# A change to a kernel

A Trainium2 kernel in raw Bass. Each change is traced through the code before it is run; then its result is given, and at the end why.

## The inputs

From the reference program:

~~~python
kernel_name = 'mk_adj_preln_d4_adj_64_9318b7'
~~~

The reference program's inputs, by name, type and shape:

~~~text
x: float32 [4096, 64]
adj: float32 [4096, 4096]
L0_gnn_t: float32 [1]
L1_gnn_W: float32 [2, 128, 64]
L2_gnn_weight: float32 [64, 64]
L2_gnn_bias: float32 [64]
L3_gnn_t: float32 [1]
L3_gnn_B: float32 [64, 64]
L3_gnn_W1: float32 [65, 256]
L3_gnn_b1: float32 [256]
L3_gnn_W2: float32 [256, 64]
L3_gnn_b2: float32 [64]
~~~

## The kernel

This version passes the check below. Parts that the changes do not touch are left out, as marked.

~~~python
from contextlib import ExitStack
import numpy as np
import concourse.bass as bass
from concourse import mybir
ALU = mybir.AluOpType
ACT = mybir.ActivationFunctionType
AX_X = mybir.AxisListType.X
F32 = mybir.dt.float32
F16 = mybir.dt.float16
BF16 = mybir.dt.bfloat16
U16 = mybir.dt.uint16
P = 128
N = 4096
D = 64
NT = N // P
W = 512
NC = N // W
TQ = 2
NQ = NT // TQ
BLK = TQ * W
CH = 4 * D
# ... lines 22 to 24 left out
L0, L1A, L1B, L2, L3 = range(5)
# ... lines 26 to 39 left out
def ch(p, c):
    return NC - 1 - c if p in (L1A, L2) else c
# ... lines 42 to 48 left out
LAND = 6
IN_SLOT = {}
LOADS = {(_p, _c): [] for _p in range(5) for _c in range(NC)}
def assign_slots():
    held = [None] * LAND
    uses = [[] for _ in range(LAND)]
    last = [-1] * LAND
    came = [0] * LAND
    for p in range(5):
        for c in range(NC):
            order = pair_order(p, c)
            here = [(p * NC + c) * PAIRS + i for i in range(PAIRS)]
            for slot in range(LAND):
                if held[slot] and held[slot][0] == ch(p, c):
                    i = order.index(held[slot][1])
                    last[slot] = here[i]
                    uses[slot].append((p, c, i))
                    IN_SLOT[p, c, i] = (slot, came[slot])
            for i, k in enumerate(order):
                if (ch(p, c), 2 * k) in CACHE_SLOT or (p, c, i) in IN_SLOT:
                    continue
                slot = last.index(min(last))
                came[slot] += 1
                LOADS[p, c].append((k, slot, tuple(uses[slot])))
                held[slot], uses[slot], last[slot] = (ch(p, c), k), [(p, c, i)], here[i]
                IN_SLOT[p, c, i] = (slot, came[slot])
assign_slots()
SCALE = 4096.0
NEIGH = 100
BIT = 128.0
L2_UNSCALE = 2.0 ** (127 - NEIGH) / SCALE
COLS = {}
_at = 0
for _name, _n in (("hop0", P), ("hop1", P), ("l2w", P), ("bT", P), ("w1t", 2),
                  ("b1", 2), ("t", 1), ("bias", D), ("ident", P), ("join", D), ("full", 1),
# ... lines 84 to 87 left out
LATE_FROM = COLS["w1"][0]
def sweep_no(p, c, i=NQ - 1):
    return NQ * (NC * SWEEPS.index(p) + c) + i
def nat_no(p, c, i=0):
    return {L0: c, L1A: 8 + c, L1B: 16 + 2 * c + i, L2: 32 + 2 * c + i, L3: 48 + c}[p]
def copied_no(p, c, i=0):
    return {L0: c, L1B: 8 + 2 * c + i}[p]
def tr_no(p, c):
    return {L0: c, L1B: 8 + c, L2: 16 + c}[p]
TOTALS = {L1A: (1, 2, 3, 4, 7, 9, 10, 11, 12, 15), L1B: (0, 5, 6, 8, 13, 14)}
def totals_at(p, c):
    return [b for b in range(NQ) if block_at(p, c, b) in TOTALS.get(p, ())]
def totalled_no(p, c, b):
    first, second = (TQ * len(TOTALS[k]) for k in (L1A, L1B))
    at = TQ * totals_at(p, c).index(b) + TQ
# ... lines 103 to 105 left out
def tanh_no(p, c):
    return {L1A: c, L1B: 8 + c}[p]
def row_no(p, c):
    return {L0: c, L1B: 8 + c, L2: 16 + c, L3: 24 + c}[p]
def rows_in_no(p, c):
    return {L1B: c, L3: 8 + c}[p]
# ... lines 112 to 114 left out
    return PRO_GROUPS + row_no(p, c)
MASKS = 8
LEAD = 6
LAG = 3
COUNTS_FIRST = {8 + _i: (2 * _i, 2 * _i + 1) for _i in range(7)}
COUNTS_FIRST[NQ - 1] = (NQ - 2,)
# ... lines 121 to 131 stand in the diff
def evac_no(c, b):
    on_dve = b in evac_on_dve(c)
    return sum((k in evac_on_dve(i)) == on_dve for i in range(c + 1) for k in range(b if i == c else NQ))
HT_PE = {L0: "turn", L1B: "turn", L2: 7}
HT_ACT = {L0: "turned", L1B: "turned", L2: 7}
ROWS_AT = 12
ROW_STAGES = {"rows": 4, "hidden": 2, "tanh0": 5, "tanh1": 6, "intra": 9}
ROW_STAGES_0 = {"rows": 11, "hidden": 9, "tanh0": 12, "tanh1": 13, "intra": 15}
STAGES_L0 = {0: 0, 1: 2, "part": 4, "stack": 6, 3: 7, 4: 9, "counts": 10, 5: 11, "weights": 12, 6: 13, 7: 15,
             "left": 16, "turn": 17, "turned": 17, "left out": 18, "hop": 19, "hopped": 20}
STAGES_L1A = {1: 2, "added": 4, "tanh": 6, "hop": 8, "hopped": 10}
STAGES_L2 = {0: 2, "join0": 4, "join1": 5, 4: 5, 5: 7, 6: 10, 7: 13, 8: 15}
STAGES_L1B = {1: 3, "added": 5, "tanh": 6, 3: 7, 4: 8, 5: 10, "turn": 12, "turned": 13, 6: 14, 8: 15}
QUICK = {L1A: {0: 0, 1: 1, 3: 1, 4: 1, 5: 1, 6: 2, 7: 5, "turn": 10, "turned": 10, "hop": 11, "hopped": 12, "part": 13,
# ... lines 146 to 152 stand in the diff
ROWS_KEPT = {6: 5, 8: 4, 9: 6, 10: 3, 12: 2, 14: 1}
LEFT_L1A = {"counts": 2, "weights": 3, "left": 5, "left out": 7}
SUM_STAGES = {"sums": 3, "result": 7, "store": 11}
def stages_after(p, c, b, before, before2):
    def at_block(stages, e):
        return [(k, e) for k, at in stages.items() if at == b]
    if p != L0 and c == 0:
        found = at_block({k: at - NQ for k, at in STAGES_L0.items()}, before2) if p == L1A else []
# ... lines 161 to 163 left out
        return found + at_block({"rows": ROWS_AT}, (p, c)) if p == L1B else found
    if p == L3:
        return at_block(SUM_STAGES, before) + at_block(ROW_STAGES, (p, c))
    if p == L1B:
        return at_block(STAGES_L1B, before) + at_block({"rows": ROWS_AT}, (p, c))
    stages = {L0: STAGES_L0, L1A: STAGES_L1A, L2: STAGES_L2}[p]
    found = at_block({k: at - NQ for k, at in stages.items()}, before2) if before2 else []
# ... lines 171 to 187 left out
def gnn_kernel(nc, x_in, adj_in, left_in_d, wts_in, tri_in, out):
    x1_d = nc.dram_tensor("x1_rows", (P, NT * D), F32, kind="Internal").ap()
    x3_d = nc.dram_tensor("x3_rows", (P, NT * D), F32, kind="Internal").ap()
    left_d = nc.dram_tensor("left_weights", (NC, NT, W), U16, kind="Internal").ap()
    hT_d = nc.dram_tensor("rows_transposed", (NC, P, 2 * P), F32, kind="Internal").ap()
    counts_d = nc.dram_tensor("counts", (NC, NT, W), BF16, kind="Internal").ap()
    rows_from = {L1B: x1_d, L3: x3_d}
    rows_to = {L0: x1_d, L2: x3_d, L3: out}
    with ExitStack() as ctx:
# ... lines 197 to 204 left out
        X = [sb(f"X{i}", [P, NT * D], F32) for i in range(2)]
        uS = sb("uS", [P, MASKS * BLK], BF16)
        wS = sb("wS", [P, WRING * BLK], F16)
        wts = sb("wts", [P, LATE_FROM], F32)
        triA = sb("triA", [P, P], BF16)
        later = sb("later", [P, P], BF16)
        lowS = sb("lowS", [NT, 2 * W], U16)
        countS = sb("countS", [2 * NT, W], BF16)
        accS = sb("accS", [P, W], F32)
        rowsT = sb("rowsT", [P, 2 * P], F32)
        natS = sb("natS", [P, CH], F32)
        xin = sb("xin", [P, CH], F32)
        zS = sb("zS", [P, CH], F32)
        tS = sb("tS", [P, CH], F32)
        hS = sb("hS", [P, CH], F32)
        rowsum = sb("rowsum", [P, NT], F32)
# ... lines 221 to 225 left out
        def totals(c):
            return uS[:, :].bitcast(F32)[:, c * W:(c + 1) * W]
        Z = wS[:, :].bitcast(F32)
        loS = later[0:NT, :].bitcast(F16)
        loadjS = lowS[:, :].bitcast(F32)
        partS = rowsT[:, :].bitcast(BF16)
        lomostS = partS[0:NT, :].bitcast(U16)
        loweightS = countS[NT:2 * NT, :].bitcast(U16)
        late_wts = wS[:, :].bitcast(F32)[:, 2 * W:2 * W + NCOLS - LATE_FROM]
        hidS = uS[:, :].bitcast(F32)[:, 0:2 * W]
        sideS = uS[:, :].bitcast(F32)[:, 2 * W:2 * W + 2 * CH]
# ... lines 237 to 240 left out
        x_all = X[1][:, :]
        pro_stats = tri_f[:, 2 * P:2 * P + 4 * NT]
        def pro_stat(k, g, n=1):
            return pro_stats[:, k * NT + g * 8:k * NT + (g + n) * 8]
        def pro_group(t, g, n=1):
            return t[:, g * 8 * D:(g + n) * 8 * D]
# ... lines 247 to 253 stand in the diff
        x_first_in, x_rest_in = sem("x_first_in"), sem("x_rest_in")
        swept = sem("swept")
        totalled, folded = sem("totalled"), sem("folded")
        sums_done, rowsum_ready = sem("sums_done"), sem("rowsum_ready")
        acc_evac = sem("acc_evac")
        nat_done, nat_evac, copy_used = sem("nat_done"), sem("nat_evac"), sem("copy_used")
        tr_done, tr_evac = sem("tr_done"), sem("tr_evac")
# ... lines 261 to 280 left out
        left_rows = sem("left_rows")
# ... lines 282 to 287 left out
        def wt(name, lo=0, hi=None, rows=(0, P)):
            a, b = COLS[name]
            of, at = (wts, 0) if a < LATE_FROM else (late_wts, LATE_FROM)
            return of[rows[0]:rows[1], a + lo - at:(b if hi is None else a + hi) - at]
        part_sums = wt("hop0")
        def tile(x, t):
            return x[:, t * D:(t + 1) * D]
        def chunk(x, c):
            return x[:, c * CH:(c + 1) * CH]
        def halves(c, lo):
            v = X[1][:, c * CH:(c + 1) * CH].bitcast(F16).rearrange("p (t w) -> p t w", w=2 * D)
            return v[:, :, lo:lo + D]
        def tile16(t):
            return X[1][:, t * D:(t + 1) * D].bitcast(F16)
        def block_of(p, c, b):
            what = (ch(p, c), block_at(p, c, b))
# ... lines 304 to 308 left out
        def wait_landed(eng, p, c, b, first=False):
            k, q = ch(p, c), block_at(p, c, b)
# ... lines 311 to 313 left out
            elif p == L0 or first:
                i = cached_pairs(k).index(q // 2)
                eng.wait_ge(cached_in[i], 16 * (cached_before(k, i) + 1))
        def masks(b):
            return uS[:, (b % MASKS) * BLK:(b % MASKS + 1) * BLK]
        def weights(b):
            return wS[:, (b % WRING) * BLK:(b % WRING + 1) * BLK]
        def left_weights(c):
            return lowS[:, (c % 2) * W:(c % 2 + 1) * W]
        def rows_t(j):
# ... lines 324 to 341 stand in the diff
            return col.rearrange("p (t o) -> p t o", o=1).to_broadcast([P, col.shape[1], D])
        def over_tiles(name):
            return wt(name).rearrange("p (o d) -> p o d", o=1).to_broadcast([P, 4, D])
        def weights_out(eng, ops, c, b):
            n = NQ * c + b
            eng.wait_ge(tri_done, n + 1)
            if n >= WRING:
                eng.wait_ge(w_used, n - WRING + 1)
# ... lines 350 to 356 stand in the diff
            else:
                ops.activation(w, of, ACT.Relu).then_inc(w_ready, 1)
        def counts_of(g):
            c, k = g // PAIRS, pair_order(L2, g // PAIRS)[g % PAIRS]
            at = (2 * g) % MASKS * BLK
            return (uS[LAST:P, at:at + 2 * BLK].rearrange("o (t w) -> o t w", w=W),
                    counts_d[ch(L2, c), 4 * k:4 * k + 4, :].rearrange("(o t) w -> o t w", o=1))
        def rows_load(eng, p, c):
            made = {L1B: L0, L3: L2}[p]
            if p == L3 and c:
                eng.wait_ge(side_ready, c)
            elif p == L3 or c:
                eng.wait_ge(copy_used, copied_no(L1B, NC - 1 if p == L3 else c - 1) + 1)
            eng.wait_ge(rows_out, 16 * (rows_out_no(made, ch(made, ch(p, c))) + 1))
            eng.dma_start(xin[:, :], chunk(rows_from[p], ch(p, c))).then_inc(rows_in, 16)
        def rows_store(eng, p, c):
            if p == L0:
                eng.wait_ge(rows_ready, c + 1)
            else:
                eng.wait_ge(nat_evac, nat_no(p, c) + 1)
            eng.dma_start(chunk(rows_to[p], ch(p, c)), zS[:, :]).then_inc(rows_out, 16)
        block = ctx.enter_context(nc.Block())
        @block.sync
        def _(sp):
            sp.dma_start(pro_group(x_all, 0), pro_group(x_in, 0)).then_inc(x_first_in, 16)
            sp.dma_start(pro_group(x_all, 1, PRO_GROUPS - 1), pro_group(x_in, 1, PRO_GROUPS - 1)).then_inc(x_rest_in, 16)
            sp.dma_start(wts[:, :], wts_in[:, 0:LATE_FROM]).then_inc(wts_in_s, 16)
            sp.dma_start(tri_f[:, 0:2 * P], tri_in).then_inc(tri_in_s, 16)
            def counts_for(g):
                sp.wait_ge(folded, 4 * g + 4)
                sp.dma_start(*counts_of(g)).then_inc(counts_in[g % (MASKS // 2)], 16)
            def left_adjacency(c):
                if c:
                    sp.wait_ge(left_made, c)
                sp.dma_start(loadjS, left_in_d[:, c * W:(c + 1) * W]).then_inc(left_adj, 16)
            def left_over(c):
                if c >= 2:
                    sp.wait_ge(weighed, c - 1)
# ... lines 395 to 402 stand in the diff
            def rows_back(c):
                sp.wait_ge(hT_out, 16 * (ch(L2, c) + 1))
                if c < 3:
                    sp.wait_ge(w_used, NQ * NC - WRING + c % 2 + 1)
                else:
                    sp.wait_ge(hidden_done, c - 1)
                sp.dma_start(hidden_rows(c), hT_d[c]).then_inc(hT_in[c % 2], 16)
# ... lines 410 to 421 left out
            def step(p, c, before, before2):
                if p == L1B and c >= NC - 3:
                    if c == NC - 3:
                        sp.wait_ge(counts_out, 16 * NC)
                    counts_for(c - NC + 3)
                if p == L2 and c == 0:
                    sp.wait_ge(left_out, 16 * NC)
# ... lines 429 to 431 left out
                if p == L3 and c == 0:
                    rows_store(sp, L2, NC - 2)
# ... lines 434 to 444 left out
                for j, (k, slot, uses) in enumerate(LOADS[p, c]):
                    load(p, c, k)
                    if p == L1B and c >= 3 and j == 1:
# ... lines 448 to 450 left out
                    if p == L2 and c >= 2 and j == 3:
                        rows_store(sp, L2, c - 2)
# ... lines 453 to 457 left out
                if (p, c) == (L3, 0):
                    sp.wait_ge(w_used, NQ * NC)
                    sp.dma_start(late_wts, wts_in[:, LATE_FROM:NCOLS]).then_inc(late_wts_in, 16)
                    rows_back(1)
                    rows_back(2)
            def rows_of(p, c, k):
                at = (ch(p, c) * PAIRS + k) * P
                return adj_in[at:at + P, :]
            def keep_pair(c, k):
                i = cached_pairs(c).index(k)
                at = CACHE_SLOT[c, 2 * k]
                if at >= late_at:
                    sp.wait_ge(swept, sweep_no(L0, 0) + 1)
                    sp.wait_ge(const_ready, 1)
                if c:
                    sp.wait_ge(cached_in[i], 16 * cached_before(c, i))
                sp.dma_start(cache[:, at * BLK:(at + 2) * BLK], rows_of(L0, c, k)).then_inc(cached_in[i], 16)
            def load(p, c, k):
                slot, uses = {what[0]: what[1:] for what in LOADS[p, c]}[k]
                for pp, pc, i in uses:
                    if pp != L2:
                        sp.wait_ge(swept, sweep_no(pp, pc, 2 * i + 1) + 1)
                    if pp in (L0, L2):
                        sp.wait_ge(u_ready, mask_no(pp, pc, 2 * i + 1) + 1)
                    for b in (2 * i, 2 * i + 1):
                        if b in totals_at(pp, pc):
                            sp.wait_ge(totalled, totalled_no(pp, pc, b))
                sp.dma_start(land[:, slot, :], rows_of(p, c, k)).then_inc(landed[slot], 16)
            sweep_steps(step, lambda before: None)
        @block.gpsimd
        def _(pool):
# ... lines 489 to 492 left out
            def layernorm(p, c):
                m = row_no(p, c)
                pool.wait_ge(rows_centred, m + 1)
                nc.gpsimd.tensor_tensor(hS[:, :], tS[:, :], tS[:, :], ALU.mult).then_inc(rows_squared, 1)
                inverse_root(norm_no(p, c), 4)
                pool.wait_ge(rstd_ready, norm_no(p, c) + 1)
                nc.gpsimd.tensor_tensor(rows4(tS), rows4(tS), spread(rstd[:, 0:4]), ALU.mult).then_inc(rows_scaled, 1)
            def side(c):
                out = sideS[:, (c % 2) * CH:(c % 2 + 1) * CH]
                if c >= 2:
                    pool.wait_ge(nat_evac, nat_no(L3, c - 1))
                pool.wait_ge(nat_evac, nat_no(L2, ch(L2, c), 1) + 1)
                pool.wait_ge(rows_in, (rows_in_no(L3, c) + 1) * 16)
                pool.wait_ge(rowsum_ready, 1)
# ... lines 507 to 509 left out
                nc.gpsimd.tensor_tensor(out, out, xin[:, :], ALU.add).then_inc(side_step, 1)
# ... lines 511 to 513 left out
                nc.gpsimd.tensor_tensor(rows4(out), rows4(out), over_tiles("b2"), ALU.add).then_inc(side_ready, 1)
            def split_rows(c):
                hi, lo = halves(c, 0), halves(c, D)
                pool.wait_ge(nat_evac, nat_no(L1B, c, 1) + 1)
                nc.gpsimd.tensor_copy(hi, rows4(natS)).then_inc(hi_rows, 1)
                pool.wait_ge(hi_rows, c + 1)
                nc.gpsimd.tensor_tensor(lo, rows4(natS), hi, ALU.subtract).then_inc(copy_used, 1)
            def step(p, c, before, before2):
                if before and before[0] in (L0, L1B, L2):
                    if before[0] == L2:
                        rows = rows4(chunk(X[0], ch(*before)))
                        if before[1] == 0:
                            pool.wait_ge(rows_kept, NC - 1)
                        nc.gpsimd.tensor_tensor(rows, rows, over_tiles("bias"), ALU.add).then_inc(biased, 1)
                    layernorm(*before)
                    if before[0] == L1B:
# ... lines 530 to 537 left out
            for g in range(1, PRO_GROUPS):
                z, t = (pro_group(a, g).rearrange("p (t d) -> p t d", d=D) for a in (x_all, pro))
                nc.gpsimd.tensor_tensor(t, z, spread(pro_stat(1, g)), ALU.add).then_inc(centred, 1)
# ... lines 541 to 544 left out
        def _(act):
            def rows_transposed(p, c):
                nc.scalar.activation(rowsT[:, :], tr_of(p, c), ACT.Copy).then_inc(tr_evac, 1)
            def epilogue(at, e):
# ... lines 549 to 551 left out
                if at == {L0: 0, L2: 0, L3: "sums"}.get(p, 1):
                    if p == L2:
                        act.wait_ge(weighed, c + 1)
                    elif p == L3:
# ... lines 556 to 559 left out
                    if nat_no(p, c):
                        act.wait_ge(nat_done, nat_no(p, c))
                    if p == L2:
                        last = nc.scalar.activation(accS[:, :], accA[:, c % 2, :], ACT.Copy, scale=L2_UNSCALE)
                    else:
                        last = nc.scalar.activation(accS[:, :], accA[:, c % 2, :], ACT.Copy)
                    last.then_inc(acc_evac, 1)
                if at == {L2: 2, L3: None}.get(p, 3):
                    if p == L0:
                        act.wait_ge(nat_done, nat_no(p, c, 0) + 1)
                        if copied_no(p, c):
                            act.wait_ge(copy_used, copied_no(p, c))
                        nc.scalar.activation(natS[:, :], nat[:, 0:CH], ACT.Copy).then_inc(nat_evac, 1)
                if at == "tanh":
                    act.wait_ge(nat_evac, nat_no(p, c, 0) + 1)
                    if p == L1B:
# ... lines 576 to 579 left out
                    nc.scalar.activation((rowsT if p == L1A else natS)[:, :], tS[:, :], ACT.Tanh).then_inc(tanh_done, 1)
                if at == "hopped":
                    act.wait_ge(hop_done, hop_no(p, c) + 1)
                    for of, to in ((0, X[1] if p == L0 else X[0]), (1, Z)):
                        nc.scalar.activation(chunk(to, ch(p, c)).rearrange("p (b t d) -> p b t d", b=2, d=D),
                                             hop_out(p, of), ACT.Copy).then_inc(hop_evac, 1)
                if at == HT_ACT.get(p, None):
                    if p == L2 and c:
                        act.wait_ge(hT_out, 16 * c)
                    act.wait_ge(tr_done, tr_no(p, c) + 1)
                    if p == L0:
                        act.wait_ge(left_made, min(c + 1, NC - 1))
                    rows_transposed(p, c)
                if at == 8 and p in (L1B, L2):
# ... lines 594 to 602 stand in the diff
                    if h == 0 and c:
                        act.wait_ge(intra_done, c)
                    nc.scalar.activation(hidS[:, h * W:(h + 1) * W].rearrange("p (i k r) -> p k i r", i=2, k=2),
                                         spare[:, 2 * h:2 * h + 2, 0:W // 2].rearrange("p k (i r) -> p k i r", i=2),
                                         ACT.Tanh,
                                         bias=hbias[:, h:h + 1]).then_inc(hidden_ready, 1)
                if at == ("store" if p == L3 else 7) and p in rows_to and not rows_by_sync(p, c):
                    rows_store(act, p, c)
                if at == "part":
                    act.wait_ge(counted, NQ * (c + 1))
# ... lines 613 to 617 left out
                    nc.scalar.activation(partS[:, :], spare[:, c % 2, :], ACT.Copy).then_inc(parts_out, 1)
                if at == "weights":
                    act.wait_ge(count_ready, c + 1)
                    act.dma_start(counts_d[c], countS[0:NT, :]).then_inc(counts_out, 16)
                    act.wait_ge(stacked, c + 1)
                    nc.scalar.activation(lomostS, countS[0:NT, :], ACT.Relu, bias=wt("full", rows=(0, NT)),
                                         scale=-BIT).then_inc(left_most, 1)
# ... lines 625 to 627 left out
            def keep_rows(k):
                act.wait_ge(copy_used, copied_no(L1B, k) + 1)
                act.wait_ge(swept, sweep_no(L1B, NC - 1, NQ - 1 - 2 * k) + 1)
                nc.scalar.activation(chunk(X[0], k), chunk(Z, k), ACT.Copy).then_inc(rows_kept, 1)
            def main(p, c, b):
                if (p, c) == (L1B, NC - 1) and b in ROWS_KEPT:
# ... lines 634 to 636 left out
                if p == L2 and b not in evac_on_dve(c):
                    weights_out(act, nc.scalar, c, b)
                if p == L2 and b % 2:
                    counts_for((NQ * c + b) // 2 + MASKS // 2)
# ... lines 641 to 644 left out
            def step(p, c, before, before2):
                for k, e in early_stages(p, c, before, before2):
                    epilogue(k, e)
                for b in range(NQ):
# ... lines 649 to 658 left out
            for g in range(1, PRO_GROUPS):
                act.wait_ge(scaled, g)
                nc.scalar.activation(pro_group(X[0], g), pro_group(pro, g), ACT.Relu, scale=float(np.sqrt(D)))\
# ... lines 662 to 664 left out
        def _(dve):
# ... lines 666 to 673 left out
            def centre(z, t, ntile):
                zv, tv = (a.rearrange("p (t d) -> p t d", d=D) for a in (z, t))
                L(nc.vector.tensor_reduce(st[:, 0:ntile], zv, AX_X, ALU.add))
                return nc.vector.scalar_tensor_tensor(out=tv, in0=spread(st[:, 0:ntile]), scalar=-1.0 / D, in1=zv,
                                                      op0=ALU.mult, op1=ALU.add)
            def variance(s0, ntile):
                L(nc.vector.tensor_reduce(st[:, 8:8 + ntile], s0.rearrange("p (t d) -> p t d", d=D), AX_X, ALU.add))
                nc.vector.tensor_scalar(var[:, 0:ntile], st[:, 8:8 + ntile], D * EPS, None, ALU.add)\
                    .then_inc(var_ready, 1)
            def centre_rows(z):
                centre(z, tS[:, :], 4).then_inc(rows_centred, 1)
            def variance_rows(p, c):
                dve.wait_ge(rows_squared, row_no(p, c) + 1)
                variance(hS[:, :], 4)
            def norm_rows(p, c, to):
                dve.wait_ge(rows_scaled, row_no(p, c) + 1)
                nc.vector.tensor_scalar(to, tS[:, :], 0.0, float(np.sqrt(D)), ALU.max, ALU.mult).then_inc(h_ready, 1)
            def epilogue(at, e):
                p, c = e
                def hop_added():
                    if tanh_no(p, c):
# ... lines 695 to 701 stand in the diff
                    return
                k = row_no(p, c)
                def sums_in():
                    dve.wait_ge(nat_evac, nat_no(p, c, 0) + 1)
                def rows_in_sbuf():
# ... lines 707 to 710 left out
                if p == L0:
                    here = chunk(X[0], c)
                    if at == 3:
# ... lines 714 to 716 left out
                        nc.vector.tensor_tensor(tS[:, :], here, natS[:, :], ALU.mult).then_inc(copy_used, 1)
                        dve.wait_ge(copy_used, copied_no(L0, c) + 1)
                        L(nc.vector.tensor_reduce(st[:, 0:4], rows4(tS), AX_X, ALU.add))
                    if at == 4:
                        L(nc.vector.tensor_scalar(st[:, 8:12], st[:, 0:4], -0.01, 1.0, ALU.mult, ALU.add))
                        rows_written()
                        nc.vector.scalar_tensor_tensor(out=tS[:, :], in0=here, scalar=-0.1,
                                                       in1=chunk(x_all, c), op0=ALU.mult, op1=ALU.add).then_inc(rows_used, 1)
                        dve.wait_ge(rows_used, k + 1)
                        nc.vector.tensor_tensor(rows4(zS), rows4(tS), spread(st[:, 8:12]), ALU.add)\
# ... lines 727 to 732 left out
                    if at == 7:
                        norm_rows(p, c, hS[:, :])
                    if at == "counts":
# ... lines 736 to 739 left out
                        nc.vector.tensor_copy(countS[0:NT, :], spare[0:NT, c % 2, :]).then_inc(count_ready, 1)
# ... lines 741 to 747 left out
                elif p in (L1B, L2):
# ... lines 749 to 751 left out
                    if at == "row sums":
                        dve.wait_ge(sums_done, 1)
                        nc.vector.tensor_scalar(rowsum[:, :], sums_p, -1.0, None, ALU.mult).then_inc(rowsum_ready, 1)
                    if at == 3:
                        if p == L1B:
                            z = chunk(Z if c < NC - 1 else X[0], c)
                            rows_in_sbuf()
                            dve.wait_ge(tanh_done, tanh_no(p, c) + 1)
                            if c == NC - 1:
                                dve.wait_ge(swept, sweep_no(L1B, c) + 1)
                            nc.vector.tensor_tensor(z, xin[:, :], natS[:, :], ALU.add).then_inc(copy_used, 1)
                            dve.wait_ge(copy_used, copied_no(p, c, 0) + 1)
                        else:
                            z = zS[:, :]
# ... lines 766 to 772 stand in the diff
                    if at == 4:
                        variance_rows(p, c)
                    if at == 5:
                        norm_rows(p, c, hS[:, :])
                else:
                    side = sideS[:, (c % 2) * CH:(c % 2 + 1) * CH]
                    if at == "result":
                        dve.wait_ge(nat_done, nat_no(p, c) + 1)
                        dve.wait_ge(side_ready, c + 1)
                        rows_written()
                        nc.vector.tensor_tensor(zS[:, :], side, nat[:, 0:CH], ALU.add).then_inc(nat_evac, 1)
            def main(p, c, b):
                if b in totals_at(p, c):
                    wait_landed(dve, p, c, b, first=True)
                    of, total = block_of(p, c, b), totals(ch(p, c))
                    if p == L1A and b == totals_at(p, c)[0]:
                        if c == 0:
                            dve.wait_ge(counted, NQ * NC)
                        nc.vector.tensor_tensor(total, of[:, 0:W], of[:, W:BLK], ALU.add).then_inc(totalled, 1)
                    else:
                        for i in range(TQ):
                            dve.wait_ge(totalled, totalled_no(p, c, b) - TQ + i)
                            nc.vector.tensor_tensor(total, total, of[:, i * W:(i + 1) * W], ALU.add)\
                                .then_inc(totalled, 1)
                if p == L1B and c < NC - 1 and b == NQ - 1:
# ... lines 798 to 806 stand in the diff
                dve.wait_ge(tanh_done, tanh_no(L1A, NC - 1) + 1)
                for h in range(2):
                    at = (2 * c + h) * 8
                    L(nc.vector.transpose(tS[:, :], totals(c)[:, h * CH:(h + 1) * CH]))
                    nc.vector.tensor_reduce(part_sums[:, at:at + 8], tS[:, :].rearrange("p (n k) -> p n k", k=NT), AX_X,
                                            ALU.add).then_inc(folded, 1)
                    dve.wait_ge(folded, 2 * c + h + 1)
            def mask(p, c, b):
                n = NQ * c + b
# ... lines 816 to 818 left out
                elif p == L2:
                    dve.wait_ge(folded, 2 * b + 2)
                rows = P if p == L0 else LAST
                nc.vector.tensor_scalar(masks(b)[0:rows, :], block_of(p, c, b)[0:rows, :], 0.0, None, ALU.not_equal)\
                    .then_inc(u_ready, 1)
            def step(p, c, before, before2):
# ... lines 825 to 836 left out
                for b in range(NQ):
# ... lines 838 to 849 left out
            L(nc.vector.tensor_reduce(pro_stat(0, 1, PRO_GROUPS - 1),
                                      pro_group(x_all, 1, PRO_GROUPS - 1).rearrange("p (t d) -> p t d", d=D), AX_X,
                                      ALU.add))
# ... lines 853 to 857 left out
            nc.vector.tensor_scalar(pro_group(X[0], 0), t, 0.0, float(np.sqrt(D)), ALU.max, ALU.mult).then_inc(x_first, 1)
            for b in range(2):
                mask(L0, 0, b)
            for g in range(1, PRO_GROUPS):
                dve.wait_ge(squared, g)
                L(nc.vector.tensor_reduce(pro_stat(0, g), pro_group(pro_sq, g).rearrange("p (t d) -> p t d", d=D), AX_X,
                                          ALU.add))
                nc.vector.tensor_scalar(pro_stat(2, g), pro_stat(0, g), D * EPS, None, ALU.add).then_inc(var_ready, 1)
# ... lines 866 to 873 left out
            nc.vector.tensor_copy(triA[:, :], tri_f[:, 0:P])
            nc.vector.tensor_copy(later[:, :], tri_f[:, P:2 * P])
            nc.vector.scalar_tensor_tensor(out=hbias[:, :], in0=wt("w1t"), scalar=wt("t"), in1=wt("b1"),
                                           op0=ALU.mult, op1=ALU.add).then_inc(const_ready, 1)
            sweep_steps(step, finish)
        @block.tensor
        def _(pe):
            def nat_free(n):
                if n:
                    pe.wait_ge(nat_evac, n)
# ... lines 884 to 893 stand in the diff
                return [(j, j * P + h * D, slice(h * D, h * D + D)) for j in range(tiles) for h in range(2)]
            def epilogue(at, e):
                p, c = e
                if p == L2 and at in ("join0", "join1") or p == L2 and c == NC - 1 and at == 1:
                    parts = {"join0": (0, 1), "join1": (2, 3)}.get(at, (0, 1, 2, 3))
                    if at != "join1":
                        nat_free(nat_no(p, c, 0))
                        pe.wait_ge(acc_evac, NC * p + c + 1)
                    for j in parts:
                        last = nc.tensor.matmul(nat_of(p, c)[:, j * D:(j + 1) * D], accS[:, j * P:(j + 1) * P], wt("join"),
                                                start=True, stop=True)
                    if at != "join0":
                        last.then_inc(nat_done, 1)
                if p != L2 and at == ("sums" if p == L3 else 1):
                    nat_free(nat_no(p, c, 0))
                    pe.wait_ge(acc_evac, NC * p + c + 1)
                    if p == L1A:
                        for h in range(2):
                            last = nc.tensor.matmul(nat[h * D:(h + 1) * D, 0:CH], wt("join"), accS[:, h * CH:(h + 1) * CH],
# ... lines 913 to 919 stand in the diff
                    tr_free(tr_no(p, c))
                    pe.wait_ge(h_ready, row_no(p, c) + 1)
                    if p == L2:
                        for i in range(2):
# ... lines 924 to 930 stand in the diff
                    if p == L2:
                        for i in range(2):
# ... lines 933 to 939 stand in the diff
                    if p == L0:
                        pe.wait_ge(tr_evac, tr_no(p, c) + 1)
                    else:
                        pe.wait_ge(tanh_done, tanh_no(p, c) + 1)
                    if hop_no(p, c):
                        pe.wait_ge(hop_evac, 2 * hop_no(p, c))
                    w = D if p == L0 else P
                    for t in (0, 2, 1, 3):
                        half = (t // 2 * D, t // 2 * D + D)
                        last = nc.tensor.matmul(spare[:, 2 + t // 2, t % 2 * w:(t % 2 + 1) * w],
                                                rows_t(t % 2)[half[0]:half[1], :],
                                                wt("hop0" if p == L0 else "hop1", 0, w, rows=half), start=True, stop=True)
                    if p == L0:
                        for h in range(2):
                            half = (h * D, (h + 1) * D)
                            last = nc.tensor.matmul(spare[half[0]:half[1], 2, CH:2 * CH], wt("hop0", D, P, rows=half),
# ... lines 956 to 961 stand in the diff
                            last = nc.tensor.matmul(sums_p[g * NT:(g + 1) * NT, :], wt("join", k * NT, (k + 1) * NT),
                                                    part_sums[:, g::4], start=(k == 0), stop=(k == 1))
                    last.then_inc(sums_done, 1)
                if at == "stack":
                    pe.wait_ge(parts_out, c + 1)
                    nc.tensor.matmul(spare[0:NT, c % 2, :], later[:, 3 * NT:4 * NT], partS[:, :],
                                     start=True, stop=True).then_inc(stacked, 1)
                if at == "hidden":
# ... lines 970 to 972 left out
                    else:
                        pe.wait_ge(tr_evac, tr_no(L2, NC - 1) + 1)
                        pe.wait_ge(late_wts_in, 16)
                    of = hidden_rows(c) if c else rowsT
                    for h in range(2):
                        for k in range(2):
                            half = (k * D, (k + 1) * D)
                            last = nc.tensor.matmul(spare[:, 2 * h + k, 0:W // 2], wt("w1", h * P, (h + 1) * P, half),
                                                    of[half[0]:half[1], :], start=True, stop=True)
                    last.then_inc(hidden_done, 1)
                if at == "intra":
                    pe.wait_ge(hidden_ready, 2 * c + 2)
                    for h in range(2):
                        last = nc.tensor.matmul(accA[h * D:(h + 1) * D, c % 2, :], wt("w2", h * D, (h + 1) * D),
                                                hidS[:, h * W:(h + 1) * W], start=False, stop=(c == 0))
                    last.then_inc(intra_done, 1)
            def rows_ready_for(p, part):
# ... lines 990 to 994 left out
                elif p in (L1A, L1B):
                    pe.wait_ge(hop_evac, 2 * hop_no(p - 1, ch(p - 1, part)) + 1)
                else:
                    pe.wait_ge(nat_evac, nat_no(L2, ch(L2, part), 1) + 1)
            def main(p, c, b, before):
                if p == L2:
# ... lines 1001 to 1003 left out
                    elif c:
                        weigh(c - 1, NQ - LAG + b)
# ... lines 1006 to 1010 left out
                of = block_of(p, c, b)
                for k in range(TQ):
                    last = nc.tensor.matmul(accA[k * D:(k + 1) * D, c % 2, :], tile(X[p % 2], TQ * q + k),
                                            of[:, k * W:(k + 1) * W], start=(b == 0), stop=(b == NQ - 1 and (p, c) != (L3, 0)))
                last.then_inc(swept, 1)
                if p == L0 and c == 0:
                    for k in COUNTS_FIRST.get(b, ()):
                        count(c, k)
                elif p == L0:
                    count(c - (b == 0), (b - 1) % NQ)
            def count(c, b):
# ... lines 1022 to 1026 left out
                for k in range(TQ):
                    t = TQ * block_at(L0, c, b) + k
                    last = nc.tensor.matmul(spare[k * D:(k + 1) * D, c % 2, :], later[:, NT - t:NT - t + D],
                                            masks(b)[:, k * W:(k + 1) * W], start=(b == 0), stop=(b == NQ - 1))
                last.then_inc(counted, 1)
            def weights_ready(n):
                c, b = n // NQ, n % NQ
                pe.wait_ge(w_ready_dve if b in evac_on_dve(c) else w_ready, evac_no(c, b) + 1)
            def triangle(c, b):
# ... lines 1036 to 1047 stand in the diff
                n, q = NQ * c + b, block_at(L2, c, b)
# ... lines 1049 to 1054 stand in the diff
                    last = nc.tensor.matmul(accA[:, c % 2, :], tile16(TQ * q + k),
                                            weights(n)[:, k * W:(k + 1) * W].bitcast(BF16),
                                            start=(b == 0 and k == 0), stop=False)
                last.then_inc(w_used, 1)
# ... lines 1059 to 1065 stand in the diff
                for k, e in early_stages(p, c, before, before2):
                    epilogue(k, e)
                s = NC * p + c
                if p == L1A and c == 0:
                    count(NC - 1, NQ - 1)
# ... lines 1071 to 1076 stand in the diff
                    for b in range(NQ - LAG, NQ):
                        weigh(before[1], b)
                if p == L3 and c < 2:
                    pe.wait_ge(nat_evac, nat_no(L2, NC - 2 + c, 1) + 1)
                for b in range(NQ):
                    main(p, c, b, before)
# ... lines 1083 to 1089 left out
def kernel(x, adj, L0_gnn_t, L1_gnn_W, L2_gnn_weight, L2_gnn_bias, L3_gnn_t, L3_gnn_B, L3_gnn_W1,
# ... lines 1091 to 1095 left out
    x_rows = np.ascontiguousarray(host(x).reshape(NT, P, D).transpose(1, 0, 2)).reshape(P, NT * D)
    blocks = np.ascontiguousarray(host(adj).reshape(NC, W, PAIRS, 2 * TQ, P).transpose(0, 2, 4, 3, 1))
    blocks = blocks.reshape(NC * PAIRS * P, PAIR)
    left = np.ascontiguousarray(host(adj)[:, LAST::P].T)
# ... lines 1100 to 1113 left out
    put_diagonal("l2w", host(L2_gnn_weight))
# ... lines 1115 to 1122 left out
    put("ident", np.eye(P, dtype=np.float32))
    eye = np.eye(D, dtype=np.float32)
    put("join", np.concatenate([eye, eye], 0))
# ... lines 1126 to 1129 left out
    tri[:, LAST] = 0.0
    tri[:, P:P + NT] = 1.0
    tri[LAST, P + NT] = 1.0
    tri[:, P + 3 * NT:P + 4 * NT] = np.tile(np.eye(NT, dtype=np.float32), (P // NT, 1))
# ... lines 1134 to 1137 left out
    out = nc.dram_tensor("out_rows", (P, NT * D), F32, kind="ExternalOutput").ap()
# ... lines 1139 to 1141 left out
    return np.ascontiguousarray(got.reshape(P, NT, D).transpose(1, 0, 2)).reshape(N, D)
~~~

## The check

Each version is built for the chip and then run in the instruction-level simulator with its race detector on. The run must end, and the outputs must be finite and agree with the reference within bounds. A version can fail by a data race, a semaphore race, a deadlock, NaN or inf, wrong values, a read of memory that it has not written, or a refusal by the build. The simulator fills memory that was never written with NaN and refuses most reads of bytes that still belong to an earlier tile.

## Change 1, to the kernel above

~~~diff
--- before.py
+++ after.py
@@ -121,11 +121,8 @@
 WRING = 4
 def evac_on_dve(c):
     return (3, 13) if c else ()
-def tri_pair(n):
-    return n % 2 if n < NQ else (n - NQ) % 3
-def tri_before(n):
-    earlier = [k for k in range(max(0, n - 3), n) if tri_pair(k) == tri_pair(n)]
-    return earlier[-1] if earlier else None
+EVAC_STEP = {13: 12}
+TRI_PAIRS = 3
 LAST = P - 1
 def mask_no(p, c, b):
     return (0 if p == L0 else NQ * NC) + NQ * c + b
@@ -146,7 +143,7 @@
                "stack": 14},
          L1B: {1: 1, "added": 2, "tanh": 3, "hop": 5, "hopped": 6},
          L2: {"tanh": 0, 4: 0, 5: 2, "turn": 8, "turned": 9, 6: 10, 7: 10, 8: 11,
-              "row sums": 12},
+              "row sums": 14},
          L3: {0: 0, 1: 1, 4: 3, 5: 5, 6: 6, 7: 8, 8: 10}}
 def rows_by_sync(p, c):
     return p == L2 and c < NC - 1
@@ -247,7 +244,7 @@
         accA = psum("accA", [P, 2, W], F32)
         work = psum("work", [P, 6, W], F32)
         spare, nat, tr = work[:, 0:4, :], work[:, 4, :], work[:, 5, :]
-        sums_p = tr[:, CH:CH + NT]
+        sums_p = accA[:, (NC - 1) % 2, CH:CH + NT]
         landed = [sem(f"landed{i}") for i in range(LAND)]
         cached_in = [sem(f"cached_in{i}") for i in range(MOST_CACHED)]
         wts_in_s, tri_in_s, late_wts_in = sem("wts_in"), sem("tri_in"), sem("late_wts_in")
@@ -324,18 +321,20 @@
             return rowsT[:, j * P:(j + 1) * P]
         def hidden_rows(c):
             return wS[:, (c % 2) * BLK:(c % 2 + 1) * BLK].bitcast(F32)[:, 0:2 * P]
-        def nat_pair(j):
-            return nat[:, 0:CH].rearrange("p (k j d) -> p j k d", k=2, j=2)[:, j]
+        def nat_pair(p, c, j):
+            return nat_of(p, c).rearrange("p (k j d) -> p j k d", k=2, j=2)[:, j]
         def hop_out(p, i):
             if p == L0 and i:
                 return spare[:, 2, CH:2 * CH].rearrange("p (b t d) -> p b t d", b=2, d=D)
             if p == L0:
                 return spare[:, 2:4, 0:P].rearrange("p b (t d) -> p b t d", d=D)
             return spare[:, 2:4, 0:2 * P].rearrange("p b (t y d) -> p y b t d", y=2, d=D)[:, i]
+        def in_place(p, c):
+            return p == L2 or (p, c) == (L1B, NC - 1)
         def nat_of(p, c):
-            return accA[:, c % 2, :] if p == L2 else nat
+            return accA[:, c % 2, 0:CH] if in_place(p, c) else nat[:, 0:CH]
         def tr_of(p, c):
-            return (accA[:, c % 2, CH:2 * CH] if p == L2 else tr[:, 0:CH])
+            return accA[:, c % 2, CH:2 * CH] if in_place(p, c) else tr[:, 0:CH]
         def rows4(t):
             return t[:, 0:CH].rearrange("p (t d) -> p t d", d=D)
         def spread(col):
@@ -350,7 +349,7 @@
             else:
                 eng.wait_ge(nat_evac, nat_no(L1B, 2 * n + 1) + 1)
                 eng.wait_ge(rows_kept, NC - 1)
-            k = tri_pair(n)
+            k = n % TRI_PAIRS
             w, of = weights(n).bitcast(U16), work[:, 2 * k:2 * k + 2, :].rearrange("p a b -> p (a b)")
             if b in evac_on_dve(c):
                 ops.tensor_scalar(w, of, 0.0, None, ALU.max).then_inc(w_ready_dve, 1)
@@ -395,8 +394,7 @@
                 sp.dma_start(left_weights(c), left_d[ch(L2, c)]).then_inc(left_in[c % 2], 16)
             def left_rows_of(c):
                 sp.wait_ge(copy_used, copied_no(L1B, c, 1) + 1)
-                for t in range(4 * c, 4 * c + 4):
-                    sp.dma_start(loS[t:t + 1, :], tile16(t)[LAST:P, :]).then_inc(left_rows, 16)
+                sp.dma_start(loS[4 * c:4 * c + 4, :], chunk(X[1], c)[LAST:P, :].bitcast(F16)).then_inc(left_rows, 16)
             def keep_rows(c):
                 sp.wait_ge(tr_evac, tr_no(L2, c) + 1)
                 sp.dma_start(hT_d[ch(L2, c)], rowsT[:, :]).then_inc(hT_out, 16)
@@ -594,9 +592,9 @@
                     act.wait_ge(nat_done, nat_no(p, c, 1) + 1)
                     if p == L1B:
                         act.wait_ge(copy_used, copied_no(p, c, 1))
-                        nc.scalar.activation(natS[:, :], nat[:, 0:CH], ACT.Copy, scale=SCALE).then_inc(nat_evac, 1)
+                        nc.scalar.activation(natS[:, :], nat_of(p, c), ACT.Copy, scale=SCALE).then_inc(nat_evac, 1)
                     else:
-                        nc.scalar.activation(chunk(X[0], ch(p, c)), nat_of(p, c)[:, 0:CH], ACT.Copy).then_inc(nat_evac, 1)
+                        nc.scalar.activation(chunk(X[0], ch(p, c)), nat_of(p, c), ACT.Copy).then_inc(nat_evac, 1)
                 if p == L3 and at in ("tanh0", "tanh1"):
                     h = int(at[-1])
                     act.wait_ge(hidden_done, c + 1)
@@ -695,7 +693,7 @@
                         dve.wait_ge(tanh_done, tanh_no(p, c))
                     dve.wait_ge(nat_done, nat_no(p, c, 0) + 1)
                     dve.wait_ge(hop_evac, 2 * hop_no(p - 1, ch(p - 1, ch(p, c))) + 2)
-                    nc.vector.tensor_tensor(tS[:, :], chunk(Z, ch(p, c)), nat[:, 0:CH], ALU.add).then_inc(nat_evac, 1)
+                    nc.vector.tensor_tensor(tS[:, :], chunk(Z, ch(p, c)), nat_of(p, c), ALU.add).then_inc(nat_evac, 1)
                 if p == L1A:
                     if at == "added":
                         hop_added()
@@ -766,7 +764,7 @@
                             rows_written()
                             dve.wait_ge(biased, c + 1)
                             dve.wait_ge(nat_done, nat_no(p, c, 0) + 1)
-                            nc.vector.tensor_tensor(z, chunk(X[0], ch(p, c)), nat_of(p, c)[:, 0:CH], ALU.add)\
+                            nc.vector.tensor_tensor(z, chunk(X[0], ch(p, c)), nat_of(p, c), ALU.add)\
                                 .then_inc(nat_evac, 1)
                             dve.wait_ge(nat_evac, nat_no(p, c, 0) + 1)
                         centre_rows(z)
@@ -798,9 +796,13 @@
                     fold_totals(c)
                 if p == L0 and (c or b >= 4):
                     mask(p, c, b)
+                if p == L2:
+                    for k in evac_on_dve(c):
+                        if EVAC_STEP.get(k) == b:
+                            weights_out(dve, nc.vector, c, k)
                 if p == L2 and NQ * c + b + LEAD < NQ * NC:
                     mask(p, (NQ * c + b + LEAD) // NQ, (b + LEAD) % NQ)
-                if p == L2 and b in evac_on_dve(c):
+                if p == L2 and b in evac_on_dve(c) and b not in EVAC_STEP:
                     weights_out(dve, nc.vector, c, b)
             def fold_totals(c):
                 dve.wait_ge(totalled, totalled_no(L1B, c, totals_at(L1B, c)[-1]))
@@ -884,10 +886,10 @@
             def tr_free(n):
                 if n:
                     pe.wait_ge(tr_evac, n)
-            def transposed(of):
+            def transposed(to, of):
                 for j in (0, 2, 1, 3):
                     half = (j // 2) * D
-                    last = nc.tensor.matmul(tr[half:half + D, (j % 2) * P:(j % 2 + 1) * P], of(j), wt("ident"),
+                    last = nc.tensor.matmul(to[half:half + D, (j % 2) * P:(j % 2 + 1) * P], of(j), wt("ident"),
                                             start=True, stop=True)
                 last.then_inc(tr_done, 1)
             def pieces(tiles):
@@ -913,7 +915,7 @@
                                                     start=True, stop=True)
                     else:
                         for j, at, half in pieces(4):
-                            last = nc.tensor.matmul(nat[half, j * D:(j + 1) * D], accS[:, at:at + D], wt("join"),
+                            last = nc.tensor.matmul(nat_of(p, c)[half, j * D:(j + 1) * D], accS[:, at:at + D], wt("join"),
                                                     start=True, stop=True)
                     last.then_inc(nat_done, 1)
                 if at == HT_PE.get(p, None):
@@ -924,7 +926,7 @@
                             last = nc.tensor.transpose(tr_of(p, c)[:, i * P:(i + 1) * P], hS[:, i * P:(i + 1) * P], wt("ident"))
                         last.then_inc(tr_done, 1)
                     else:
-                        transposed(lambda j: tile(hS, j))
+                        transposed(tr_of(p, c), lambda j: tile(hS, j))
                 if at == {L1B: 6, L2: 8}.get(p):
                     nat_free(nat_no(p, c, 1))
                     pe.wait_ge(tr_evac, tr_no(p, c) + 1)
@@ -933,7 +935,7 @@
                             last = nc.tensor.matmul(nat_of(p, c)[:, i * P:(i + 1) * P], rows_t(i), wt("bT"), start=True, stop=True)
                     else:
                         for j, at, half in pieces(2):
-                            last = nc.tensor.matmul(nat_pair(j)[half], rowsT[:, at:at + D], wt("l2w"),
+                            last = nc.tensor.matmul(nat_pair(p, c, j)[half], rowsT[:, at:at + D], wt("l2w"),
                                                     start=True, stop=True)
                     last.then_inc(nat_done, 1)
                 if at == "hop":
@@ -956,6 +958,7 @@
                                                     rowsT[half[0]:half[1], :], start=True, stop=True)
                     last.then_inc(hop_done, 1)
                 if at == "row sums":
+                    pe.wait_ge(nat_evac, nat_no(L1B, NC - 1, 1) + 1)
                     pe.wait_ge(folded, 2 * NC)
                     for g in range(4):
                         for k in range(2):
@@ -1036,12 +1039,10 @@
                 n, g = NQ * c + b, PAIRS * c + b // 2
                 pe.wait_ge(u_ready, mask_no(L2, c, b) + 1)
                 pe.wait_ge(counts_in[g % (MASKS // 2)], 16 * (g // (MASKS // 2) + 1))
-                if tri_before(n) is not None:
-                    weights_ready(tri_before(n))
-                elif n >= NQ:
-                    pe.wait_ge(rowsum_ready, 1)
+                if n >= TRI_PAIRS:
+                    weights_ready(n - TRI_PAIRS)
                 for k in range(TQ):
-                    last = nc.tensor.matmul(work[:, 2 * tri_pair(n) + k, :], triA[:, :], masks(b)[:, k * W:(k + 1) * W],
+                    last = nc.tensor.matmul(work[:, 2 * (n % TRI_PAIRS) + k, :], triA[:, :], masks(b)[:, k * W:(k + 1) * W],
                                             start=True, stop=True)
                 last.then_inc(tri_done, 1)
             def weigh(c, b):
@@ -1049,6 +1050,9 @@
                 weights_ready(n)
                 if c == 0 and b % 2 == 0:
                     pe.wait_ge(copy_used, copied_no(L1B, q // 2, 1) + 1)
+                if c == 1 and b == 0:
+                    pe.wait_ge(nat_evac, nat_no(L1B, NC - 1, 1) + 1)
+                    pe.wait_ge(rowsum_ready, 1)
                 if c >= 2 and b == 0:
                     pe.wait_ge(nat_evac, nat_no(L2, c - 2, 1) + 1)
                 for k in range(TQ):
@@ -1059,7 +1063,7 @@
                 if b == NQ - 1:
                     pe.wait_ge(left_in[c % 2], 16 * (c // 2 + 1))
                     if c == 0:
-                        pe.wait_ge(left_rows, 16 * NT)
+                        pe.wait_ge(left_rows, 16 * NC)
                     nc.tensor.matmul(accA[:, c % 2, :], loS, left_weights(c).bitcast(BF16),
                                      start=False, stop=True).then_inc(weighed, 1)
             def step(p, c, before, before2):
@@ -1071,6 +1075,8 @@
                 if p == L2 and c == 0:
                     pe.wait_ge(count_ready, NC)
                     pe.wait_ge(hop_evac, 2 * hop_no(L1A, NC - 1) + 2)
+                    pe.wait_ge(tr_evac, tr_no(L1B, NC - 2) + 1)
+                    pe.wait_ge(nat_evac, nat_no(L1B, NC - 2, 1) + 1)
                 if s >= 2:
                     pe.wait_ge(acc_evac, s - 1)
                 if p == L3 and c == 0:
~~~

### Trace

**Step 1, the hunks.**
- `tri_pair`/`tri_before` are removed; `EVAC_STEP = {13: 12}` and `TRI_PAIRS = 3` are added.
- "row sums" moves from block 12 to 14 of (L2, 0).
- `sums_p` moves from `tr` (work bank 5) to `accA[:, 1, 256:288]`.
- `nat_pair`, `nat_of` and `tr_of` use `in_place`: (L1B, 7) now lives in `accA[:, 1]`.
- `weights_out` and `triangle` take pair `n % 3`.
- `left_rows_of`: one DMA per chunk replaces four; the final wait becomes `16 * NC`.
- ACT and DVE reads go through `nat_of(p, c)`.
- DVE evacuates b=13 at step 12, ahead of the mask.
- `transposed` takes its target; the PE join and l2w products use `nat_of`/`nat_pair`.
- PE gains waits at row sums, at `weigh(1, 0)` and at (L2, 0) entry; `triangle` loses `rowsum_ready`.

**Step 2, banks 4 and 5 in L2.** Triangle n=2 now writes work banks 4 and 5 (`nat`, `tr`) in L2's first chunk. Could a reader of those banks still be running? The last users outside `accA` are (L1B, 6). Its second nat result is number 16+12+1 = 29, and the new wait is `nat_evac >= 30`. Its transpose is number 14, and the wait is `tr_evac >= 15`. ACT's stage 8 for it sits at block 15 of (L1B, 7), which every engine reaches before L2. These waits close both banks and can be met.

**Step 3, (L1B, 7) in accA bank 1.** The join writes columns 0:256 after `acc_evac >= 8*2+7+1 = 24`, so ACT has read the sweep result. `hop_added` on DVE waits for `nat_done`, then increments `nat_evac` to 31. The turn writes columns 256:512 of the same bank. Can it collide with the DVE read? It waits for `h_ready`, which follows tanh, which waits for that `nat_evac`. ACT reads the transpose after `tr_done`. PE's l2w product waits for `tr_evac >= 16` and `nat_free(31)`. ACT's stage 8 waits for `nat_done >= 32` and brings `nat_evac` to 32. Every access to the bank is chained. `start=True` clears bits over the bank, but no group is open there: L2 chunk 0 accumulates in bank 0.

**Step 4, row sums.** `sums_p` covers columns 256:288, over the old transpose. PE waits for `nat_evac >= nat_no(L1B, 7, 1) + 1 = 32`, the last reader of bank 1. ACT reaches that at block 11 and PE at block 14, so no cycle arises: ACT's evacuations up to 11 need triangles up to 11 and, through `w_used`, weighings up to 7, all of which PE issues before block 14. The four outputs start at partitions 0, 32, 64 and 96, each in its own quadrant. DVE reads after `sums_done` and increments `rowsum_ready`.

**Step 5, who overwrites bank 1 next.** L2 chunk 1 starts with `weigh(1, 0)`, where `start=(b == 0 and k == 0)`. The new lines wait for `nat_evac >= 32` and `rowsum_ready >= 1`. DVE issued its read at block 14 of chunk 0, so the wait ends. Dropping `rowsum_ready` from `triangle` is right because bank 5 no longer holds the sums.

**Step 6, ring of three pairs.** n=0,1,2 take pairs 0,1,2 with no earlier triangle. n=3 waits for `weights_ready(0)`, and n=16 (pair 1) waits for `weights_ready(13)`, ACT's since chunk 0 has no DVE evacuation. n=32 waits for n=29 = (1, 13), the second DVE one: `evac_no` = 1, so `w_ready_dve >= 2`. Reader and writer both use `n % 3`. The last, n=127, takes pair 1. PE's `weigh(7, 15)` waits for its weights, so in-order PE reuses work banks in L3 only after evacuation, subject to the omitted part of that branch.

**Step 7, DVE's earlier evacuation.** For c=1, DVE at step 12 waits for `tri_done >= 30` (n=29) and `w_used >= 26`. Does PE need something that DVE issues only later? Triangle (1, 13) needs its mask, issued LEAD=6 earlier at step 7; its counts, issued by ACT at step 5; and weights n=26, from ACT at step 10. `w_used >= 26` means n=25 was weighed, b=9, three behind step 12. The exact lines in PE's `main` are left out; `weigh(c - 1, NQ - LAG + b)` fixes the lag at 3. PE's turn for the previous chunk is at block 13 and needs `h_ready` from DVE block 10. The mask issued after the evacuation is n=34, which PE needs only in the next chunk. DVE order stays 3, then 13, so the counts in `evac_no` hold. For c=7 the same holds. b=3 is kept by `b not in EVAC_STEP`, so nothing is issued twice. No cycle shows.

**Step 8, the new DMA.** Source: `chunk(X[1], c)[LAST:P, :].bitcast(F16)`, one partition, 256 fp32 = 512 halves. Destination: `loS[4 * c:4 * c + 4, :]`, four partitions of 128 halves. Order: tile 4c+i occupies halves 128i to 128i+127, which is row 4c+i, so the values match the four old DMAs. The destination steps partitions in dim 0, as the Trainium skill's DMA rules page demands; the source stays inside its partition. Shapes [1, 512] and [4, 128] differ while both hold 512 elements. Does the builder object? The skill describes engine choice from each side's own slowest dimension, so unlike patterns are legal on the chip; it does not say whether the builder wants equal shapes. `counts_of` equalises its shapes explicitly, which keeps some doubt open.

**Step 9, its semaphore.** Eight DMAs at 16 give 128 = `16 * NC`, waited for only as a full total, so sharing is sound. Each waits for `copy_used` of its chunk, whose low half was written last by Pool.

**Step 10, operands and names.** `nat_of(p, c)` is always 256 columns; L2's uses `j*D` and `i*P` stay within that. L1A, L0 and L3 still get `nat[:, 0:CH]`. The L2 reads dropped `[:, 0:CH]` with the same extent. `to[half:half + D, ...]` covers columns 0:256 of `tr_of`. Each DVE add has one PSUM input. No printed line still uses the removed names.

**Step 11, weighing.** No race, cycle or wrong value follows from the printed lines. The riskiest new access is the row-sum region and (L1B, 7) in `accA[:, 1]` against `weigh(1, 0)`; `pe.wait_ge(rowsum_ready, 1)` with the `nat_evac` wait closes it. The remaining doubt is a build refusal of the unlike DMA shapes, then omitted PE `main` lines. The forecast is a pass.

Verdict before the run: it passes the check (chance of passing: 79 in 100).

### Result

The version passed the check. It also gave the right result on a Trainium2 chip.

## Why change 1 passed

A near version failed with a data race:

~~~text
PsumBankConflict: PSUM bank conflict (core 0): Activation READ(accA) and the earlier PE WRITE(accA) both use PSUM bank 1, partitions 0-31, and nothing orders them: the earlier instruction is PE instruction #1400 and engine Activation is only synchronized with PE instructions through #1392.
Prior Instruction I-6292 :  PE Matmult out=[dt.float32@accA_set+768:[[1024, 32], [1, 32]]] in=[dt.float32@wts_set:[[774, 128], [4, 32]], dt.float32@wts_set+741:[[774, 128], [1, 32]]] start_tensor_calc=False stop_tensor_calc=True tile_size=(128, 32) tile_position=(0, 0) 
[cut]
~~~

From that version to this one:

~~~diff
--- before.py
+++ after.py
@@ -144,5 +144,5 @@
          L1B: {1: 1, "added": 2, "tanh": 3, "hop": 5, "hopped": 6},
          L2: {"tanh": 0, 4: 0, 5: 2, "turn": 8, "turned": 9, 6: 10, 7: 10, 8: 11,
-              "row sums": 12},
+              "row sums": 14},
          L3: {0: 0, 1: 1, 4: 3, 5: 5, 6: 6, 7: 8, 8: 10}}
 def rows_by_sync(p, c):
@@ -959,4 +959,5 @@
                     last.then_inc(hop_done, 1)
                 if at == "row sums":
+                    pe.wait_ge(nat_evac, nat_no(L1B, NC - 1, 1) + 1)
                     pe.wait_ge(folded, 2 * NC)
                     for g in range(4):
~~~

The place most easily broken is PSUM bank 1 of `accA`. This change puts both the (L1B, 7) result, columns 0:256, and the new `sums_p`, columns 256:288, there. ACT reads the result in `nc.scalar.activation(natS[:, :], nat_of(p, c), ACT.Copy, scale=SCALE)` at block 11 of (L2, 0). PE then writes the row sums. The bytes are disjoint, but the bank and quadrant are the same. The PSUM page forbids two engines there at once, and the simulator's message applies the same rule.

The near version wrote the sums at block 12, after `pe.wait_ge(folded, 2 * NC)` alone. `folded` comes from DVE and says nothing about ACT's read. Its message names a PE write at `accA_set+768`, which is bank 1 (512) plus column 256, partitions 0-31, against an ACT read. ACT was synchronised with PE only through #1392, while the write was #1400. The read is likely the `natS` copy: the earlier transpose read is already closed by PE's `tr_evac` wait.

Here `pe.wait_ge(nat_evac, nat_no(L1B, NC - 1, 1) + 1)`, value 32, holds the first sum matmul until that copy has completed. Moving to block 14 only places the wait later in issue order; the semaphore gives the order. Block 14 without the wait, and the wait at block 12, are not run.

The trace in hindsight. Step 4 decided it: it found the wait at 32, named the last reader of bank 1, and showed that ACT reaches it at block 11. Steps 3 and 5 closed the bank's earlier and later uses (`acc_evac` 24, `nat_evac` 31 and 32, `rowsum_ready` 1). Step 8 went from engine choice to "unlike patterns are legal on the chip"; the build and the chip run settle that such a transfer is accepted here. Steps 6 and 7 leaned on left-out lines of PE's `main`; the pass shows no cycle or race met there in the simulator.

To carry over. When a result is moved into a PSUM bank that another result still occupies, check that the writing engine waits for the last reader of the whole bank and quadrant, even where the columns are disjoint and an unrelated semaphore is already awaited.
